# A change to a kernel

A Trainium2 kernel in Tile for eight cores. Each change is traced through the code before it is run; then its result is given, and at the end why.

## The inputs

From the reference program:

~~~python
kernel_name = 'mk_xattn_ffn_d1_seqx_r8_41d876'
~~~

The reference program's inputs, by name, type and shape, before any split over the cores:

~~~text
x: bfloat16 [4, 256, 256]
ctx_1024: bfloat16 [4, 256, 128]
L0_xattn_in_proj_w: bfloat16 [256, 128]
L0_xattn_conv_w: bfloat16 [256, 4]
L0_xattn_conv_b: bfloat16 [256]
L0_xattn_x_proj_w: bfloat16 [40, 256]
L0_xattn_dt_proj_w: bfloat16 [256, 8]
L0_xattn_dt_proj_b: bfloat16 [256]
L0_xattn_A_log: bfloat16 [256, 16]
L0_xattn_D: bfloat16 [256]
L0_ffn_wg: bfloat16 [8, 256]
L0_ffn_gate_w: bfloat16 [8, 256, 512]
L0_ffn_up_w: bfloat16 [8, 256, 512]
L0_ffn_down_w: bfloat16 [8, 512, 256]
L0_ffn_shared_gate_w: bfloat16 [256, 512]
L0_ffn_shared_up_w: bfloat16 [256, 512]
L0_ffn_shared_down_w: bfloat16 [512, 256]
~~~

## The kernel

This version passes the check below.

~~~python
import numpy as np
import ml_dtypes
import concourse.bass as bass
import concourse.tile as tile
from concourse import mybir
BF = mybir.dt.bfloat16
F32 = mybir.dt.float32
AF = mybir.ActivationFunctionType
ALU = mybir.AluOpType
GROUPS = [list(range(8))]
def input_shard_spec():
    return {
        "ctx_1024": (("core_b", "hbm"), None, None),
        "L0_xattn_dt_proj_w": ("core_a", None),
        "L0_xattn_dt_proj_b": ("core_a",),
        "L0_xattn_A_log": ("core_a", None),
        "L0_xattn_D": ("core_a",),
    }
def _consts():
    p = np.arange(128)
    m = np.arange(128)
    sel = (p[:, None, None] % 32 == 8 * np.arange(4)[None, :, None] + m[None, None, :] // 16)
    win = np.arange(248)[None, :] == 120 + m[:, None] // 16
    parts = [sel.reshape(128, 512), win]
    return np.concatenate([a.astype(np.float32) for a in parts], axis=1).astype(ml_dtypes.bfloat16)
def kernel(tc, ins, outs):
    nc = tc.nc
    x, ctx = ins["x"], ins["ctx_1024"]
    out = outs[0]
    c_sel = nc.inline_tensor(_consts(), name="kconst_b")
    with tc.sbuf_pool(name="c", bufs=1) as cp, tc.sbuf_pool(name="w", bufs=1) as wp, tc.sbuf_pool(
        name="s", bufs=1
    ) as sp, tc.psum_pool(name="pa", bufs=3) as pa, tc.psum_pool(name="pb", bufs=2) as pb, tc.psum_pool(
        name="pm", bufs=1
    ) as pm, tc.manual_schedule():
        body(tc, nc, ins, x, ctx, out, c_sel, cp, wp, sp, pa, pb, pm)
def body(tc, nc, ins, x, ctx, out, c_sel, cp, wp, sp, pa, pb, pm):
    V, S, G, T, Q = nc.vector, nc.scalar, nc.gpsimd, nc.tensor, nc.sync
    NU = 4
    cw = sp.tile([128, 2, 4], BF, name="cw")
    ipw = sp.tile([128, 2, 128], BF, name="ipw")
    ctxn = sp.tile([128, 2, 128], BF, name="ctxn")
    cvb = sp.tile([128, 2], BF, name="cvb")
    zr = sp.tile([128, 256], BF, name="zr")
    xk = [sp.tile([64, 256], BF, name=f"xk{c}") for c in range(2)]
    dtl = sp.tile([8, 256], BF, name="dtl")
    xbc = sp.tile([128, 2, 256], BF, name="xbc")
    dtw = sp.tile([128, 8], BF, name="dtw")
    alog = sp.tile([128, 16], BF, name="alog")
    dtb = sp.tile([128, 1], BF, name="dtb")
    dD = sp.tile([128, 1], BF, name="dD")
    wgn = sp.tile([8, 256], BF, name="wgn")
    csel = cp.tile([128, 760], BF, name="csel")
    ident = cp.tile([128, 128], BF, name="ident")
    id32 = cp.tile([128, 128], F32, name="id32")
    xpw = ins["L0_xattn_x_proj_w"]
    S.preload_act_table_set("silu_and_others")
    Q.dma_start(out=cw[:], in_=ins["L0_xattn_conv_w"].rearrange("(k p) d -> p k d", p=128))
    Q.dma_start(out=ipw[:], in_=ins["L0_xattn_in_proj_w"].rearrange("(k p) d -> p k d", p=128))
    Q.dma_start(out=ctxn[:], in_=ctx[0].rearrange("(k p) d -> p k d", p=128))
    Q.dma_start(out=dtl[:], in_=xpw[0:8, :])
    for i in range(2):
        Q.dma_start(
            out=xbc[:, i, :], in_=xpw[8 + 16 * i : 24 + 16 * i, :].unsqueeze(0).to_broadcast([8, 16, 256])
        )
    Q.dma_start(out=csel[:], in_=c_sel[:, :])
    Q.dma_start(out=wgn[:], in_=ins["L0_ffn_wg"][:, :])
    pid = nc.partition_id()
    h = pid // 4
    S.dma_start(out=zr[:], in_=x.rearrange("b l c -> (b l) c")[bass.ds((pid % 4) * 256 + (pid // 4) * 128, 128), :])
    for c in range(2):
        S.dma_start(out=xk[c][:], in_=x[:, bass.ds(pid * 16 + 128 * c, 16), :])
    G.memset(ident[:], 0.0)
    G.affine_select(
        out=ident[:], in_=ident[:], compare_op=ALU.not_equal, fill=1.0, base=0, pattern=[[-1, 128]],
        channel_multiplier=1,
    )
    G.dma_start(out=cvb[:], in_=ins["L0_xattn_conv_b"].rearrange("(k p) -> p k", p=128))
    G.dma_start(out=dtw[:], in_=ins["L0_xattn_dt_proj_w"][:, :])
    G.dma_start(out=dtb[:], in_=ins["L0_xattn_dt_proj_b"][:].unsqueeze(1))
    G.dma_start(out=alog[:], in_=ins["L0_xattn_A_log"][:, :])
    G.dma_start(out=dD[:], in_=ins["L0_xattn_D"][:].unsqueeze(1))
    sel = csel[:, 0:512]
    win = csel[:, 512:760]
    gw = wp.tile([128, 9, 2, 512], BF, name="gw")
    uw = wp.tile([128, 9, 2, 512], BF, name="uw")
    dw = wp.tile([128, 9, 4, 256], BF, name="dw")
    def load(t, n, pat, e0, e1):
        if e0 == 8:
            Q.dma_start(out=t[:, 8], in_=ins[f"L0_ffn_shared_{n}_w"].rearrange(pat[2:], p=128))
        else:
            Q.dma_start(out=t[:, e0:e1], in_=ins[f"L0_ffn_{n}_w"][e0:e1].rearrange(pat, p=128))
    GP, DP = "e (k p) i -> p e k i", "e (k p) i -> p e k i"
    GP1, DP1 = "  (k p) i -> p k i", "  (k p) i -> p k i"
    load(gw, "gate", GP1, 8, 9)
    load(uw, "up", GP1, 8, 9)
    for e in range(0, 8, 2):
        load(gw, "gate", GP, e, e + 2)
    for e in range(0, 6, 2):
        load(uw, "up", GP, e, e + 2)
    warm = cp.tile([128, 256], BF, name="warm")
    V.memset(warm[:], 0.0)
    pwm = pm.tile([128, 256], F32, name="pwm", tag="misc")
    def keep_warm(n):
        for _ in range(n):
            T.matmul(pwm[:], lhsT=warm[:, 0:128], rhs=warm[:], start=True, stop=True)
    keep_warm(9)
    ctxT = sp.tile([128, 259], BF, name="ctxT")
    V.memset(ctxT[:, 0:3], 0.0)
    dA = [[sp.tile([128, 4, 130], F32, name=f"dA{c}{q}") for q in range(NU)] for c in range(2)]
    dBu = [[sp.tile([128, 4, 130], BF, name=f"dBu{c}{q}") for q in range(NU)] for c in range(2)]
    hs = [[sp.tile([128, 4, 130], F32, name=f"hs{c}{q}") for q in range(NU)] for c in range(2)]
    hc = [[sp.tile([128, 4, 128], BF, name=f"hc{c}{q}") for q in range(NU)] for c in range(2)]
    dub = [[sp.tile([128, 4, 128], BF, name=f"dub{c}{q}") for q in range(NU)] for c in range(2)]
    eps = cp.tile([128, 1], F32, name="eps")
    nhalf = cp.tile([128, 1], F32, name="nhalf")
    V.memset(eps[:], 1e-5)
    V.memset(nhalf[:], -0.5)
    for c in range(2):
        for q in range(NU):
            V.memset(dA[c][q][:, :, 0:2], 0.0)
            V.memset(dBu[c][q][:, :, 0:2], 0.0)
    V.tensor_copy(id32[:], ident[:])
    cw32 = sp.tile([128, 4], F32, name="cw32")
    diag = sp.tile([128, 2, 4, 128], BF, name="diag")
    wk = sp.tile([128, 2, 4, 128], BF, name="wk")
    V.tensor_copy(cw32[:], cw[:, 1, :])
    for i, k in ((0, 0), (0, 1), (0, 2), (0, 3), (1, 0)):
        V.tensor_scalar(
            out=diag[:, i, k, :], in0=ident[:], scalar1=cw[:, i, k : k + 1], scalar2=None, op0=ALU.mult
        )
    for k in range(1, 4):
        S.activation(diag[:, 1, k, :], ident[:], AF.Copy, scale=cw32[:, k : k + 1])
    pw = [pa.tile([128, 512], F32, name="pw", tag="a") for _ in range(2)]
    T.matmul(pw[0][:], lhsT=ipw[:, 0, :], rhs=diag[:, 0].rearrange("p k e -> p (k e)"), start=True, stop=True)
    T.matmul(pw[1][:], lhsT=ipw[:, 1, :], rhs=diag[:, 1].rearrange("p k e -> p (k e)"), start=True, stop=True)
    pt = pb.tile([128, 2, 128], BF, name="pt", tag="b")
    for i in range(2):
        T.transpose(pt[:, i, :], ctxn[:, i, :], ident[:])
    ptd = pb.tile([8, 128], BF, name="ptd", tag="b")
    T.transpose(ptd[:], dtw[:], ident[:])
    wkf = wk[:].rearrange("p a k e -> p a (k e)")
    V.tensor_copy(wkf[:, 0, 0:256], pw[0][:, 0:256])
    S.copy(wkf[:, 0, 256:512], pw[0][:, 256:512])
    V.tensor_copy(ctxT[:, 3:259], pt[:].rearrange("p k d -> p (k d)"))
    S.copy(wkf[:, 1, 0:256], pw[1][:, 0:256])
    V.tensor_copy(wkf[:, 1, 256:512], pw[1][:, 256:512])
    dtwT = sp.tile([8, 128], BF, name="dtwT")
    V.tensor_copy(dtwT[:], ptd[:])
    pu = pa.tile([128, 2, 256], F32, name="pu", tag="a")
    for i in range(2):
        for k in range(4):
            T.matmul(pu[:, i, :], lhsT=wk[:, i, k, :], rhs=ctxT[:, k : k + 256], start=(k == 0), stop=(k == 3))
    u = sp.tile([128, 2, 256], BF, name="u")
    for i in range(2):
        S.activation(u[:, i, :], pu[:, i, :], AF.Silu, bias=cvb[:, i : i + 1])
    S.preload_act_table_set("natural_log_exp_and_others")
    pwd = pb.tile([128, 2, 128], F32, name="pwd", tag="b")
    for k in range(2):
        T.matmul(pwd[:, k, :], lhsT=dtl[:, k * 128 : (k + 1) * 128], rhs=dtwT[:], start=True, stop=True)
    ptb = pa.tile([128, 4, 128], BF, name="ptb", tag="a")
    for i in range(2):
        for k in range(2):
            T.transpose(ptb[:, 2 * i + k, :], xbc[:, i, k * 128 : (k + 1) * 128], ident[:])
    wdt = sp.tile([128, 2, 128], BF, name="wdt")
    V.tensor_copy(wdt[:], pwd[:])
    wbc = sp.tile([128, 2, 2, 128], BF, name="wbc")
    V.tensor_copy(wbc[:].rearrange("p a b c -> p (a b c)"), ptb[:].rearrange("p a b -> p (a b)"))
    A = sp.tile([128, 16], F32, name="A")
    S.activation(A[:], alog[:], AF.Exp)
    selA = sp.tile([128, 32, 16], BF, name="selA")
    um = sp.tile([128, 256], BF, name="um")
    pd = pb.tile([128, 256], F32, name="pd", tag="b")
    for k in range(2):
        T.matmul(pd[:], lhsT=wdt[:, k, :], rhs=u[:, k, :], start=(k == 0), stop=(k == 1))
    pbc = pa.tile([128, 2, 256], F32, name="pbc", tag="a")
    for i in range(2):
        for k in range(2):
            T.matmul(pbc[:, i, :], lhsT=wbc[:, i, k, :], rhs=u[:, k, :], start=(k == 0), stop=(k == 1))
    dm = sp.tile([128, 256], F32, name="dm")
    de = sp.tile([128, 256], F32, name="de")
    dl = sp.tile([128, 256], F32, name="dl")
    bc = sp.tile([128, 2, 256], BF, name="bc")
    delta = sp.tile([128, 256], BF, name="delta")
    du = sp.tile([128, 256], BF, name="du")
    CS = [slice(0, 128), slice(128, 256)]
    V.tensor_scalar(out=dm[:, CS[0]], in0=pd[:, CS[0]], scalar1=dtb[:], scalar2=40.0, op0=ALU.add, op1=ALU.min)
    V.tensor_copy(um[:], u[:].rearrange("p k l -> p (k l)")[:, bass.ds(h * 256, 256)])
    V.tensor_scalar(out=dm[:, CS[1]], in0=pd[:, CS[1]], scalar1=dtb[:], scalar2=40.0, op0=ALU.add, op1=ALU.min)
    S.activation(de[:, CS[0]], dm[:, CS[0]], AF.Exp)
    S.activation(dl[:, CS[0]], de[:, CS[0]], AF.Ln, bias=1.0)
    S.activation(de[:, CS[1]], dm[:, CS[1]], AF.Exp)
    S.activation(dl[:, CS[1]], de[:, CS[1]], AF.Ln, bias=1.0)
    V.tensor_tensor(
        selA[:], sel.rearrange("p (r n) -> p r n", n=16), A[:].unsqueeze(1).to_broadcast([128, 32, 16]), op=ALU.mult
    )
    V.tensor_copy(bc[:, 0, :], pbc[:, 0, :])
    for c in range(2):
        V.scalar_tensor_tensor(delta[:, CS[c]], pd[:, CS[c]], dtb[:], dl[:, CS[c]], op0=ALU.add, op1=ALU.max)
        V.tensor_tensor(du[:, CS[c]], delta[:, CS[c]], um[:, CS[c]], op=ALU.mult)
    units = [(c, q) for c in range(2) for q in range(NU)]
    def feed(c, q):
        cs = CS[c]
        qs = slice(32 * q, 32 * q + 32)
        pA = pa.tile([128, 4, 128], F32, name="pA", tag="a")
        pB = pb.tile([128, 4, 128], F32, name="pB", tag="b")
        for r in range(4):
            T.matmul(
                pA[:, r, :], lhsT=selA[qs, 8 * r : 8 * r + 8, :].rearrange("p a n -> p (a n)"), rhs=delta[qs, cs],
                start=True, stop=True,
            )
        for r in range(4):
            T.matmul(pB[:, r, :], lhsT=sel[qs, 128 * r : 128 * r + 128], rhs=du[qs, cs], start=True, stop=True)
        S.activation(dA[c][q][:, :, 2:130], pA[:], AF.Exp, scale=-1.0)
        if (c, q) == (0, 0):
            dub[0][0] = pB
        else:
            S.copy(dub[c][q][:], pB[:])
    def drive(c, q):
        V.tensor_tensor(
            dBu[c][q][:, :, 2:130], dub[c][q][:],
            bc[:, 0, CS[c]].unsqueeze(1).to_broadcast([128, 4, 128]), op=ALU.mult,
        )
    def scan(c, q):
        V.tensor_tensor_scan(
            hs[c][q][:].rearrange("p a l -> p (a l)"), dA[c][q][:].rearrange("p a l -> p (a l)"),
            dBu[c][q][:].rearrange("p a l -> p (a l)"), 0.0, op0=ALU.mult, op1=ALU.add,
        )
    def readout(c, q):
        if c == 0:
            G.tensor_copy(dBu[1][q][:, :, 1:2], hs[0][q][:, :, 129:130])
        G.tensor_tensor(
            hc[c][q][:], hs[c][q][:, :, 2:130], bc[:, 1, CS[c]].unsqueeze(1).to_broadcast([128, 4, 128]), op=ALU.mult
        )
    pys = {}
    def fold(c, q):
        if q == 0:
            pys[c] = pm.tile([128, 128], F32, name="py", tag="py")
            T.matmul(pys[c][:], lhsT=diagD[:], rhs=um[:, CS[c]], start=True, stop=False)
        for r in range(4):
            g = 4 * q + r
            T.matmul(
                pys[c][:], lhsT=win[:, 120 - 8 * g : 248 - 8 * g], rhs=hc[c][q][:, r, :], start=False, stop=(g == 15)
            )
    X = [sp.tile([128, 8, 16], F32, name=f"X{c}") for c in range(2)]
    F = [sp.tile([128, 4, 256], BF, name=f"F{c}") for c in range(2)]
    sz = sp.tile([128, 256], F32, name="sz")
    diagD = sp.tile([128, 128], BF, name="diagD")
    yg = [sp.tile([128, 128], F32, name=f"yg{c}") for c in range(2)]
    def gate(c):
        V.tensor_tensor(yg[c][:], pys[c][:], sz[:, CS[c]], op=ALU.mult)
    def exchange(c):
        with tc.collective(replica_groups=GROUPS, shared_outs=[X[c][:]], sems=1) as cc:
            (rs,) = cc.sems
            n = cc.remote_dma_broadcast_einops(
                X[c][:], yg[c][:], remote_sem=rs, rearrange="R p (S a) -> S p R a"
            )
            cc.wait_inc(rs, n, acquire=[X[c][:]])
    feed(0, 0)
    drive(0, 0)
    feed(0, 1)
    scan(0, 0)
    G.tensor_scalar(out=diagD[:], in0=ident[:], scalar1=dD[:], scalar2=None, op0=ALU.mult)
    V.tensor_copy(bc[:, 1, :], pbc[:, 1, :])
    readout(0, 0)
    feed(0, 2)
    drive(0, 1)
    drive(0, 2)
    scan(0, 1)
    feed(0, 3)
    zst = sp.tile([128, 6], F32, name="zst")
    zmv = sp.tile([128, 2], F32, name="zmv")
    V.bn_stats(zst[:], zr[:])
    V.bn_aggr(zmv[:], zst[:])
    zve = sp.tile([128, 1], F32, name="zve")
    zrs = sp.tile([128, 1], F32, name="zrs")
    G.tensor_tensor(zve[:], zmv[:, 1:2], eps[:], op=ALU.add)
    G.tensor_tensor(zrs[:], zve[:], nhalf[:], op=ALU.pow)
    readout(0, 1)
    drive(0, 3)
    scan(0, 2)
    readout(0, 2)
    zn = sp.tile([128, 256], F32, name="zn")
    V.tensor_scalar(out=zn[:], in0=zr[:], scalar1=zmv[:, 0:1], scalar2=zrs[:], op0=ALU.subtract, op1=ALU.mult)
    ze = sp.tile([128, 256], F32, name="ze")
    zl = sp.tile([128, 256], F32, name="zl")
    zs = sp.tile([128, 256], F32, name="zs")
    feed(1, 0)
    S.activation(ze[:], zn[:], AF.Exp, scale=-1.0)
    S.activation(zl[:], ze[:], AF.Ln, bias=1.0)
    S.activation(zs[:], zl[:], AF.Exp, scale=-1.0)
    fold(0, 0)
    scan(0, 3)
    V.tensor_tensor(sz[:], zn[:], zs[:], op=ALU.mult)
    readout(0, 3)
    feed(1, 1)
    fold(0, 1)
    fold(0, 2)
    drive(1, 0)
    scan(1, 0)
    drive(1, 1)
    feed(1, 2)
    pwg = pb.tile([128, 2, 8], BF, name="pwg", tag="b")
    for k in range(2):
        T.transpose(pwg[:, k, :], wgn[:, k * 128 : (k + 1) * 128], ident[0:8, 0:8])
    wgT = sp.tile([128, 2, 8], F32, name="wgT")
    fold(0, 3)
    gate(0)
    readout(1, 0)
    exchange(0)
    V.tensor_copy(wgT[:], pwg[:])
    V.memset(dw[0:1, 8, 0, 0:1], 0.0)
    load(uw, "up", GP, 6, 8)
    load(dw, "down", DP1, 8, 9)
    load(dw, "down", DP, 0, 2)
    load(dw, "down", DP, 2, 4)
    feed(1, 3)
    st = {}
    def ln_stats(c):
        ptx = pm.tile([64, 256], F32, name="ptx", tag="misc")
        Xk = X[c][:].rearrange("p (k b) a -> p k (b a)", k=2)
        for k in range(2):
            cols = slice(128 * k, 128 * k + 128)
            T.matmul(ptx[:, cols], lhsT=ident[0:64, 0:64], rhs=xk[c][:, cols], start=True, stop=False)
            T.matmul(ptx[:, cols], lhsT=Xk[:, k, :], rhs=id32[:], start=False, stop=True)
        Xb = sp.tile([128, 2, 64], BF, name=f"Xb{c}")
        G.tensor_copy(Xb[:], Xk)
        s6 = sp.tile([64, 6], F32, name=f"s6{c}")
        mv = sp.tile([64, 2], F32, name=f"mv{c}")
        V.bn_stats(s6[:], ptx[:])
        V.bn_aggr(mv[:], s6[:])
        rstd = sp.tile([64, 1], F32, name=f"rstd{c}")
        if c == 0:
            lv = sp.tile([64, 1], F32, name="lv")
            S.activation(lv[:], mv[:, 1:2], AF.Ln, bias=eps[0:64, :])
            S.activation(rstd[:], lv[:], AF.Exp, scale=-0.5)
            S.preload_act_table_set("silu_and_others")
        else:
            ve = sp.tile([64, 1], F32, name="ve")
            G.tensor_tensor(ve[:], mv[:, 1:2], eps[0:64, :], op=ALU.add)
            G.tensor_tensor(rstd[:], ve[:], nhalf[0:64, :], op=ALU.pow)
        st[c] = dict(ptx=ptx, Xb=Xb, mv=mv, rstd=rstd)
    def ln_apply(c):
        d = st[c]
        xt = sp.tile([64, 256], F32, name=f"xt{c}")
        V.tensor_scalar(
            out=xt[:], in0=d["ptx"][:], scalar1=d["mv"][:, 0:1], scalar2=d["rstd"][:], op0=ALU.subtract, op1=ALU.mult
        )
        pxh = pm.tile([128, 2, 64], F32, name="pxh", tag="misc")
        for k in range(2):
            T.transpose(pxh[:, k, :], xt[:, 128 * k : 128 * k + 128], id32[0:64, 0:64])
        d["xb"] = xb = sp.tile([128, 2, 64], BF, name=f"xb{c}")
        xh = sp.tile([128, 2, 64], F32, name=f"xh{c}")
        V.tensor_copy(xb[:], pxh[:])
        S.copy(xh[:], pxh[:])
        d["xtb"] = xtb = sp.tile([64, 256], BF, name=f"xtb{c}")
        G.tensor_copy(xtb[:], xt[:])
        pl = pm.tile([64, 8], F32, name="pl", tag="misc")
        d["pl"] = pl
        for k in range(2):
            T.matmul(pl[:], lhsT=xh[:, k, :], rhs=wgT[:, k, :], start=(k == 0), stop=(k == 1))
    def route(c):
        d = st[c]
        pl = d["pl"]
        lg = sp.tile([64, 8], F32, name=f"lg{c}")
        V.tensor_copy(lg[:], pl[:])
        m8 = sp.tile([64, 8], F32, name=f"m8{c}")
        V.max(m8[:], lg[:])
        nb = sp.tile([64, 1], F32, name=f"nb{c}")
        V.tensor_scalar(out=nb[:], in0=m8[:, 0:1], scalar1=m8[:, 1:2], scalar2=-0.5, op0=ALU.add, op1=ALU.mult)
        th = sp.tile([64, 8], F32, name=f"th{c}")
        S.activation(th[:], lg[:], AF.Tanh, bias=nb[:])
        mk = sp.tile([64, 8], F32, name=f"mk{c}")
        V.tensor_scalar(out=mk[:], in0=lg[:], scalar1=m8[:, 1:2], scalar2=0.5, op0=ALU.is_ge, op1=ALU.mult)
        we = sp.tile([64, 8], BF, name=f"we{c}")
        V.scalar_tensor_tensor(we[:], th[:], 1.0, mk[:], op0=ALU.add, op1=ALU.mult)
        wd = sp.tile([64, 8, 64], BF, name=f"wd{c}")
        d["wd"] = wd
        V.tensor_tensor(
            wd[:], ident[0:64, 0:64].unsqueeze(1).to_broadcast([64, 8, 64]),
            we[:].unsqueeze(2).to_broadcast([64, 8, 64]), op=ALU.mult,
        )
    def spread(c):
        d = st[c]
        d["xw"] = xw = sp.tile([128, 2, 8, 64], BF, name=f"xw{c}")
        for k in range(2):
            px = pb.tile([128, 8, 64], F32, name="px", tag="b")
            T.matmul(
                px[:].rearrange("p e t -> p (e t)"), lhsT=d["xtb"][:, 128 * k : 128 * k + 128],
                rhs=d["wd"][:].rearrange("p e t -> p (e t)"), start=True, stop=True,
            )
            if k == 0:
                S.copy(xw[:, k], px[:])
            else:
                V.tensor_copy(xw[:, k], px[:])
    SETS = ([8], [0, 1], [2, 3], [4, 5], [6, 7])
    def up(c, j, gate_side):
        d = st[c]
        es = SETS[j]
        ne = len(es)
        pool, tag, wt = (pa, "a", gw) if gate_side else (pb, "b", uw)
        p = pool.tile([128, 2, 4, 64], F32, name="ph", tag=tag)
        for i, e in enumerate(es):
            for f in range(4):
                for k in range(2):
                    xr = d["xb"][:, k, :] if gate_side or e == 8 else d["xw"][:, k, e, :]
                    T.matmul(
                        p[:, i, f, :], lhsT=wt[:, e, k, 128 * f : 128 * f + 128], rhs=xr, start=(k == 0), stop=(k == 1)
                    )
        if gate_side:
            d["sg", j] = sg = sp.tile([128, 2, 4, 64], BF, name=f"sg{c}{j}")
            S.activation(sg[:, 0:ne], p[:, 0:ne], AF.Silu)
        else:
            d["at", j] = at = sp.tile([128, 2, 4, 64], BF, name=f"at{c}{j}")
            V.tensor_tensor(at[:, 0:ne], d["sg", j][:, 0:ne], p[:, 0:ne], op=ALU.mult)
    def start_out(c):
        d = st[c]
        d["po"] = po = pm.tile([128, 128], F32, name="po", tag="po")
        for k in range(2):
            T.matmul(
                po[64 * k : 64 * k + 64, :], lhsT=d["Xb"][:, k, :], rhs=ident[:], start=True, stop=False,
                skip_group_check=True,
            )
            T.matmul(
                po[64 * k : 64 * k + 64, :], lhsT=ident[0:64, 0:64], rhs=xk[c][:, 128 * k : 128 * k + 128],
                start=False, stop=False, skip_group_check=True,
            )
    def down(c, j):
        d = st[c]
        po = d["po"]
        for i, e in enumerate(SETS[j]):
            for f in range(4):
                for k in range(2):
                    T.matmul(
                        po[64 * k : 64 * k + 64, :], lhsT=d["at", j][:, i, f, :],
                        rhs=dw[:, e, f, 128 * k : 128 * k + 128],
                        start=False, stop=(e == 7 and f == 3), skip_group_check=True,
                    )
    def finish(c):
        po = st[c]["po"]
        fo = sp.tile([128, 128], BF, name=f"fo{c}")
        V.tensor_copy(fo[:], po[:])
        with tc.collective(replica_groups=GROUPS, shared_outs=[F[c][:]], sems=1) as cc:
            (rs,) = cc.sems
            n = 0
            for k in range(2):
                n += cc.remote_dma_broadcast_einops(
                    F[c][:, :, 128 * k : 128 * k + 128], fo[64 * k : 64 * k + 64, :],
                    remote_sem=rs, repeat="R (b a) c -> S (R a) b c", sizes={"b": 4},
                )
            cc.wait_inc(rs, n, acquire=[F[c][:]])
        Q.dma_start(out=out[:, 128 * c : 128 * c + 128, :].rearrange("b p c -> p b c"), in_=F[c][:])
    scan(1, 1)
    fold(1, 0)
    drive(1, 2)
    readout(1, 1)
    scan(1, 2)
    drive(1, 3)
    ln_stats(0)
    readout(1, 2)
    scan(1, 3)
    fold(1, 1)
    readout(1, 3)
    ln_apply(0)
    up(0, 0, True)
    up(0, 0, False)
    up(0, 1, True)
    route(0)
    fold(1, 2)
    up(0, 2, True)
    fold(1, 3)
    gate(1)
    exchange(1)
    V.memset(dw[0:1, 4, 0, 0:1], 0.0)
    load(dw, "down", DP, 4, 6)
    load(dw, "down", DP, 6, 8)
    spread(0)
    up(0, 3, True)
    up(0, 1, False)
    up(0, 4, True)
    up(0, 2, False)
    ln_stats(1)
    up(0, 3, False)
    up(0, 4, False)
    ln_apply(1)
    start_out(0)
    for j in range(3):
        down(0, j)
    route(1)
    for j in range(3, 5):
        down(0, j)
    finish(0)
    spread(1)
    up(1, 0, True)
    up(1, 0, False)
    up(1, 1, True)
    up(1, 2, True)
    up(1, 1, False)
    up(1, 3, True)
    up(1, 2, False)
    up(1, 4, True)
    up(1, 3, False)
    up(1, 4, False)
    start_out(1)
    for j in range(5):
        down(1, j)
    finish(1)
~~~

## The check

Each version is built for the chip and then run in the instruction-level simulator with its race detector on. The run must end, and the outputs must be finite and agree with the reference within bounds. A version can fail by a data race, a semaphore race, a deadlock, NaN or inf, wrong values, a read of memory that it has not written, or a refusal by the build. The simulator fills memory that was never written with NaN and refuses most reads of bytes that still belong to an earlier tile. Tile gives a tile its slot at its first write; tiles of one tag take their slots in the order in which the code first writes them, while other ready work may be reordered; a deadlock over slots is found when the kernel is built.

## Change 1, to the kernel above

~~~diff
--- before.py
+++ after.py
@@ -54,6 +54,8 @@
     ident = cp.tile([128, 128], BF, name="ident")
     id32 = cp.tile([128, 128], F32, name="id32")
     xpw = ins["L0_xattn_x_proj_w"]
+    warm = cp.tile([128, 256], BF, name="warm")
+    V.memset(warm[:], 0.0)
     S.preload_act_table_set("silu_and_others")
     Q.dma_start(out=cw[:], in_=ins["L0_xattn_conv_w"].rearrange("(k p) d -> p k d", p=128))
     Q.dma_start(out=ipw[:], in_=ins["L0_xattn_in_proj_w"].rearrange("(k p) d -> p k d", p=128))
@@ -65,11 +67,10 @@
         )
     Q.dma_start(out=csel[:], in_=c_sel[:, :])
     Q.dma_start(out=wgn[:], in_=ins["L0_ffn_wg"][:, :])
-    pid = nc.partition_id()
-    h = pid // 4
-    S.dma_start(out=zr[:], in_=x.rearrange("b l c -> (b l) c")[bass.ds((pid % 4) * 256 + (pid // 4) * 128, 128), :])
+    pid = Q.partition_id()
+    Q.dma_start(out=zr[:], in_=x.rearrange("b l c -> (b l) c")[bass.ds((pid % 4) * 256 + (pid // 4) * 128, 128), :])
     for c in range(2):
-        S.dma_start(out=xk[c][:], in_=x[:, bass.ds(pid * 16 + 128 * c, 16), :])
+        Q.dma_start(out=xk[c][:], in_=x[:, bass.ds(pid * 16 + 128 * c, 16), :])
     G.memset(ident[:], 0.0)
     G.affine_select(
         out=ident[:], in_=ident[:], compare_op=ALU.not_equal, fill=1.0, base=0, pattern=[[-1, 128]],
@@ -98,13 +99,11 @@
         load(gw, "gate", GP, e, e + 2)
     for e in range(0, 6, 2):
         load(uw, "up", GP, e, e + 2)
-    warm = cp.tile([128, 256], BF, name="warm")
-    V.memset(warm[:], 0.0)
     pwm = pm.tile([128, 256], F32, name="pwm", tag="misc")
     def keep_warm(n):
         for _ in range(n):
             T.matmul(pwm[:], lhsT=warm[:, 0:128], rhs=warm[:], start=True, stop=True)
-    keep_warm(9)
+    keep_warm(11)
     ctxT = sp.tile([128, 259], BF, name="ctxT")
     V.memset(ctxT[:, 0:3], 0.0)
     dA = [[sp.tile([128, 4, 130], F32, name=f"dA{c}{q}") for q in range(NU)] for c in range(2)]
@@ -120,6 +119,8 @@
         for q in range(NU):
             V.memset(dA[c][q][:, :, 0:2], 0.0)
             V.memset(dBu[c][q][:, :, 0:2], 0.0)
+    vpid = V.partition_id()
+    h = vpid // 4
     V.tensor_copy(id32[:], ident[:])
     cw32 = sp.tile([128, 4], F32, name="cw32")
     diag = sp.tile([128, 2, 4, 128], BF, name="diag")
@@ -133,10 +134,11 @@
         S.activation(diag[:, 1, k, :], ident[:], AF.Copy, scale=cw32[:, k : k + 1])
     pw = [pa.tile([128, 512], F32, name="pw", tag="a") for _ in range(2)]
     T.matmul(pw[0][:], lhsT=ipw[:, 0, :], rhs=diag[:, 0].rearrange("p k e -> p (k e)"), start=True, stop=True)
-    T.matmul(pw[1][:], lhsT=ipw[:, 1, :], rhs=diag[:, 1].rearrange("p k e -> p (k e)"), start=True, stop=True)
     pt = pb.tile([128, 2, 128], BF, name="pt", tag="b")
     for i in range(2):
         T.transpose(pt[:, i, :], ctxn[:, i, :], ident[:])
+    keep_warm(1)
+    T.matmul(pw[1][:], lhsT=ipw[:, 1, :], rhs=diag[:, 1].rearrange("p k e -> p (k e)"), start=True, stop=True)
     ptd = pb.tile([8, 128], BF, name="ptd", tag="b")
     T.transpose(ptd[:], dtw[:], ident[:])
     wkf = wk[:].rearrange("p a k e -> p a (k e)")
@@ -155,6 +157,14 @@
     for i in range(2):
         S.activation(u[:, i, :], pu[:, i, :], AF.Silu, bias=cvb[:, i : i + 1])
     S.preload_act_table_set("natural_log_exp_and_others")
+    zst = sp.tile([128, 6], F32, name="zst")
+    zmv = sp.tile([128, 2], F32, name="zmv")
+    V.bn_stats(zst[:], zr[:])
+    V.bn_aggr(zmv[:], zst[:])
+    zve = sp.tile([128, 1], F32, name="zve")
+    zrs = sp.tile([128, 1], F32, name="zrs")
+    G.tensor_tensor(zve[:], zmv[:, 1:2], eps[:], op=ALU.add)
+    G.tensor_tensor(zrs[:], zve[:], nhalf[:], op=ALU.pow)
     pwd = pb.tile([128, 2, 128], F32, name="pwd", tag="b")
     for k in range(2):
         T.matmul(pwd[:, k, :], lhsT=dtl[:, k * 128 : (k + 1) * 128], rhs=dtwT[:], start=True, stop=True)
@@ -195,9 +205,13 @@
         selA[:], sel.rearrange("p (r n) -> p r n", n=16), A[:].unsqueeze(1).to_broadcast([128, 32, 16]), op=ALU.mult
     )
     V.tensor_copy(bc[:, 0, :], pbc[:, 0, :])
+    S.copy(bc[:, 1, :], pbc[:, 1, :])
     for c in range(2):
         V.scalar_tensor_tensor(delta[:, CS[c]], pd[:, CS[c]], dtb[:], dl[:, CS[c]], op0=ALU.add, op1=ALU.max)
         V.tensor_tensor(du[:, CS[c]], delta[:, CS[c]], um[:, CS[c]], op=ALU.mult)
+        if c == 0:
+            zn = sp.tile([128, 256], F32, name="zn")
+            V.tensor_scalar(out=zn[:], in0=zr[:], scalar1=zmv[:, 0:1], scalar2=zrs[:], op0=ALU.subtract, op1=ALU.mult)
     units = [(c, q) for c in range(2) for q in range(NU)]
     def feed(c, q):
         cs = CS[c]
@@ -261,27 +275,16 @@
     feed(0, 1)
     scan(0, 0)
     G.tensor_scalar(out=diagD[:], in0=ident[:], scalar1=dD[:], scalar2=None, op0=ALU.mult)
-    V.tensor_copy(bc[:, 1, :], pbc[:, 1, :])
     readout(0, 0)
     feed(0, 2)
     drive(0, 1)
     drive(0, 2)
     scan(0, 1)
     feed(0, 3)
-    zst = sp.tile([128, 6], F32, name="zst")
-    zmv = sp.tile([128, 2], F32, name="zmv")
-    V.bn_stats(zst[:], zr[:])
-    V.bn_aggr(zmv[:], zst[:])
-    zve = sp.tile([128, 1], F32, name="zve")
-    zrs = sp.tile([128, 1], F32, name="zrs")
-    G.tensor_tensor(zve[:], zmv[:, 1:2], eps[:], op=ALU.add)
-    G.tensor_tensor(zrs[:], zve[:], nhalf[:], op=ALU.pow)
     readout(0, 1)
     drive(0, 3)
     scan(0, 2)
     readout(0, 2)
-    zn = sp.tile([128, 256], F32, name="zn")
-    V.tensor_scalar(out=zn[:], in0=zr[:], scalar1=zmv[:, 0:1], scalar2=zrs[:], op0=ALU.subtract, op1=ALU.mult)
     ze = sp.tile([128, 256], F32, name="ze")
     zl = sp.tile([128, 256], F32, name="zl")
     zs = sp.tile([128, 256], F32, name="zs")
@@ -289,9 +292,9 @@
     S.activation(ze[:], zn[:], AF.Exp, scale=-1.0)
     S.activation(zl[:], ze[:], AF.Ln, bias=1.0)
     S.activation(zs[:], zl[:], AF.Exp, scale=-1.0)
+    G.tensor_tensor(sz[:], zn[:], zs[:], op=ALU.mult)
     fold(0, 0)
     scan(0, 3)
-    V.tensor_tensor(sz[:], zn[:], zs[:], op=ALU.mult)
     readout(0, 3)
     feed(1, 1)
     fold(0, 1)
@@ -306,14 +309,9 @@
     wgT = sp.tile([128, 2, 8], F32, name="wgT")
     fold(0, 3)
     gate(0)
+    exchange(0)
     readout(1, 0)
-    exchange(0)
     V.tensor_copy(wgT[:], pwg[:])
-    V.memset(dw[0:1, 8, 0, 0:1], 0.0)
-    load(uw, "up", GP, 6, 8)
-    load(dw, "down", DP1, 8, 9)
-    load(dw, "down", DP, 0, 2)
-    load(dw, "down", DP, 2, 4)
     feed(1, 3)
     st = {}
     def ln_stats(c):
@@ -325,6 +323,16 @@
             T.matmul(ptx[:, cols], lhsT=Xk[:, k, :], rhs=id32[:], start=False, stop=True)
         Xb = sp.tile([128, 2, 64], BF, name=f"Xb{c}")
         G.tensor_copy(Xb[:], Xk)
+        if c == 0:
+            G.memset(uw[0:1, 6, 0, 0:1], 0.0)
+            load(uw, "up", GP, 6, 8)
+            load(dw, "down", DP1, 8, 9)
+            load(dw, "down", DP, 0, 2)
+            load(dw, "down", DP, 2, 4)
+        else:
+            G.memset(dw[0:1, 4, 0, 0:1], 0.0)
+            load(dw, "down", DP, 4, 6)
+            load(dw, "down", DP, 6, 8)
         s6 = sp.tile([64, 6], F32, name=f"s6{c}")
         mv = sp.tile([64, 2], F32, name=f"mv{c}")
         V.bn_stats(s6[:], ptx[:])
@@ -350,15 +358,17 @@
         for k in range(2):
             T.transpose(pxh[:, k, :], xt[:, 128 * k : 128 * k + 128], id32[0:64, 0:64])
         d["xb"] = xb = sp.tile([128, 2, 64], BF, name=f"xb{c}")
-        xh = sp.tile([128, 2, 64], F32, name=f"xh{c}")
+        d["xh"] = xh = sp.tile([128, 2, 64], F32, name=f"xh{c}")
         V.tensor_copy(xb[:], pxh[:])
         S.copy(xh[:], pxh[:])
         d["xtb"] = xtb = sp.tile([64, 256], BF, name=f"xtb{c}")
         G.tensor_copy(xtb[:], xt[:])
+    def logits(c):
+        d = st[c]
         pl = pm.tile([64, 8], F32, name="pl", tag="misc")
         d["pl"] = pl
         for k in range(2):
-            T.matmul(pl[:], lhsT=xh[:, k, :], rhs=wgT[:, k, :], start=(k == 0), stop=(k == 1))
+            T.matmul(pl[:], lhsT=d["xh"][:, k, :], rhs=wgT[:, k, :], start=(k == 0), stop=(k == 1))
     def route(c):
         d = st[c]
         pl = d["pl"]
@@ -452,18 +462,21 @@
         Q.dma_start(out=out[:, 128 * c : 128 * c + 128, :].rearrange("b p c -> p b c"), in_=F[c][:])
     scan(1, 1)
     fold(1, 0)
+    keep_warm(6)
     drive(1, 2)
     readout(1, 1)
     scan(1, 2)
     drive(1, 3)
     ln_stats(0)
     readout(1, 2)
+    fold(1, 1)
+    keep_warm(6)
     scan(1, 3)
-    fold(1, 1)
     readout(1, 3)
     ln_apply(0)
     up(0, 0, True)
     up(0, 0, False)
+    logits(0)
     up(0, 1, True)
     route(0)
     fold(1, 2)
@@ -471,9 +484,6 @@
     fold(1, 3)
     gate(1)
     exchange(1)
-    V.memset(dw[0:1, 4, 0, 0:1], 0.0)
-    load(dw, "down", DP, 4, 6)
-    load(dw, "down", DP, 6, 8)
     spread(0)
     up(0, 3, True)
     up(0, 1, False)
@@ -482,17 +492,19 @@
     ln_stats(1)
     up(0, 3, False)
     up(0, 4, False)
+    start_out(0)
+    for j in range(2):
+        down(0, j)
     ln_apply(1)
-    start_out(0)
-    for j in range(3):
+    for j in range(2, 4):
         down(0, j)
+    logits(1)
     route(1)
-    for j in range(3, 5):
-        down(0, j)
+    down(0, 4)
     finish(0)
-    spread(1)
     up(1, 0, True)
     up(1, 0, False)
+    spread(1)
     up(1, 1, True)
     up(1, 2, True)
     up(1, 1, False)
~~~

### Trace

1. The hunks, in order.
 - `warm` and its memset move to the top.
 - `zr` and `xk` loads move from the S queue to the Q queue, with `pid = Q.partition_id()`.
 - `keep_warm(9)` becomes `keep_warm(11)`, writing `pwm` (pool `pm`, tag `misc`, one slot).
 - `vpid = V.partition_id()` and `h = vpid // 4` follow the V memsets.
 - The `pw[1]` matmul moves behind the `pt` transposes and a `keep_warm(1)`.
 - The `zst/zmv/zve/zrs` block moves before `pwd`; `zn` moves into the delta loop at `c == 0`.
 - `bc[:, 1, :]` is now written by `S.copy`, before the delta loop.
 - `sz` goes from V to G, before `fold(0, 0)`.
 - `exchange(0)` precedes `readout(1, 0)`.
 - The late weight loads move into `ln_stats`, behind G memsets of one element.
 - `logits(c)` is split from `ln_apply(c)`, with `d["xh"]`.
 - Two `keep_warm(6)` are added, one before `ln_stats(0)` and one after it.
 - `down(0, j)` is split 2/2/1; `spread(1)` follows `up(1, 0, False)`.

2. Names and registers. `pid` feeds only `bass.ds` on Q DMAs, and it is Q's own value. `h` is read only in `V.tensor_copy(um[:], ... bass.ds(h * 256, 256))`, on V. For core 5, `h` = 1, so columns 256:512 of the 512 are taken; for core 0, columns 0:256. For core 7, `zr` starts at row 3*256 + 128 = 896 and ends at 1024; `xk[1]` starts at 7*16 + 128 = 240 and ends at 256. These are the same bounds as before. Every use stays on the engine that owns the register.

3. Early z statistics. `zr` is written by the Q DMA, printed before `V.bn_stats(zst[:], zr[:])`. `eps` and `nhalf` are memset before the new place. `zrs` comes from G before `V.tensor_scalar(out=zn...)`. `zn` is bound at the first trip of the loop, in `body`'s own scope, and the activations that read it follow. Tile orders V against G through the tiles. `sz`, `zn` and `zs` are all [128, 256] F32 in SBUF, which G may read; the pool has named `sz` before that line, and `gate(0)` reads it later.

4. `S.copy(bc[:, 1, :], pbc[:, 1, :])`. Is this a bank conflict with `V.tensor_copy(bc[:, 0, :], pbc[:, 0, :])`? `pbc` is 2*256*4 = 2048 bytes, one bank, and the Trainium skill's PSUM page says that two readers on one bank and quadrant collide. Tile's tracker serializes two engines on one bank of a tensor, so the pair is ordered. ScalarE reads PSUM and writes BF16 to SBUF, which is legal. `readout(0, 0)` reads `bc[:, 1]` afterwards, and `pbc` is freed earlier than before.

5. PSUM order at the start. The tag `a` order is `pw0, pw1, pu, ptb, pbc`. `pw1` is now written after `pt`, which has tag `b`, so neither tag changes its own sequence. `keep_warm(1)` writes `pwm` while it still holds the `misc` slot. The operand `warm` was memset at the top.

6. `exchange(0)` before `readout(1, 0)`. `gate(0)` writes `yg[0]` first. Could the receive wait hold work that the peers need? The send needs `fold(0, 3)` and `gate(0)`, and those need readouts (0,0) to (0,3), all printed earlier. `readout(1, 0)` feeds only chunk 1. Every core sends before it needs the received `X[0]`, so no cycle forms.

7. Weight loads. `G.memset(uw[0:1, 6, 0, 0:1], 0.0)` follows `G.tensor_copy(Xb[:], Xk)`; `load(uw, "up", GP, 6, 8)` overwrites that element, and Tile orders this write-after-write. First reader: `up(0, 4, False)`, experts 6 and 7, later. `dw[8]`, `dw[0:2]` and `dw[2:4]` are loaded in `ln_stats(0)`; `dw[4:6]` and `dw[6:8]` in `ln_stats(1)`. `down(0, 0)` reads expert 8, `down(0, 1)` 0 and 1, `down(0, 2)` 2 and 3, `down(0, 3)` 4 and 5, `down(0, 4)` 6 and 7; all are printed after `ln_stats(1)`. The Q loads carry no cross-core obligation, so waiting on them cannot stall a peer.

8. Down split. `for j in range(2)`, `range(2, 4)`, then `down(0, 4)`: each j from 0 to 4 once, and `stop` falls on e == 7 in the last. `po` has its own tag, and `start_out(0)` comes first. The transposes and logits in between write `misc`, another bank, so they do not clear `po`'s bits.

9. `logits` and `spread`. `d["xh"]` is written by `S.copy` in `ln_apply(c)` before `logits(c)`, and `route(c)` reads `pl` after. `up(1, 0, ...)` uses expert 8, so `xr` is `d["xb"]`; `xw` is first needed by `up(1, 1, False)`, after `spread(1)`. The `sg` entry of each j is produced before its up side.

10. Slot order of `misc`, one slot: `pwm, ptx0, pxh0, pl0, ptx1, pxh1, pl1`. Each has its last reader before the next first write, except possibly `pwm`. The first `keep_warm(6)`, after `fold(1, 0)`, precedes `ptx0`. The second stands after `ln_stats(0)` and `fold(1, 1)` and still writes `pwm`. The first write of `ptx0`, `T.matmul(ptx[:, cols], lhsT=ident...)`, needs the slot, and the release of `pwm` depends on all its accessors, these six included.

11. Does that close a cycle? If PE's order were the printed order strictly, `ptx0` would wait on matmuls behind it on the same queue, a deadlock over the slot. The six matmuls read only `warm` and write only `pwm`; nothing of `ptx0` or `fold(1, 1)` feeds them. They are ready long before. The rule in the check holds first writes of one tag in order and lets other ready work be reordered, and these are not first writes. With that, the six go ahead of `ptx0`, `pwm` is released, and `ptx0` takes the slot. No wrong bytes are possible, since the slot is not given away before the release. What remains open is whether `tc.manual_schedule()` pins the order, which the printed lines do not show.

12. The rest of the placements have ordered writers and readers. The riskiest new access is the second `keep_warm(6)` on `pwm`; it closes by `T.matmul(pwm[:], lhsT=warm[:, 0:128], rhs=warm[:], ...)` having no input from the blocked work. Should the order be pinned, the build would report a deadlock before anything else. The forecast is a pass, with that deadlock as the main alternative.

Verdict before the run: it passes the check (chance of passing: 57 in 100).

### Result

The version deadlocked.

~~~text
concourse.bass_interp.DeadlockException: Deadlock detected!
Tile ptx_518 (needed by I-519, InstMatmult from kernel.py::322) is waiting for a slot of tag 'misc' of pool 'pm' (bufs=1); all of that tag's slots are held by pwm_168.
If the tiles on a line above must be live at the same time, raise bufs= for their tag or give some of them another tag.
Core 0, ins I-520, InstMatmult from kernel.py::323 deadlocked waiting for instruction I-519, InstMatmult from kernel.py::322 to start in instruction I-520
Core 0, ins I-521, InstMatmult from kernel.py::322 deadlocked waiting for instruction I-520, InstMatmult from kernel.py::323 to start in instruction I-521
Core 0, ins I-522, InstMatmult from kernel.py::323 deadlocked waiting for instruction I-520, InstMatmult from kernel.py::323 to start in instruction I-522
Core 0, ins I-522, InstMatmult from kernel.py::323 deadlocked waiting for instruction I-521, InstMatmult from kernel.py::322 to start in instruction I-522
Core 0, ins I-532, InstBNStats from kernel.py::338 deadlocked waiting for instruction I-520, InstMatmult from kernel.py::323 to complete in instruction I-532
Core 0, ins I-532, InstBNStats from kernel.py::338 deadlocked waiting for instruction I-522, InstMatmult from kernel.py::323 to complete in instruction I-532
Core 0, ins I-533, InstBNStatsAggregate from kernel.py::339 deadlocked waiting for instruction I-532, InstBNStats from kernel.py::338 to complete in instruction I-533
Core 0, ins I-536, InstActivation from kernel.py::343 deadlocked waiting for instruction I-533, InstBNStatsAggregate from kernel.py::339 to complete in instruction I-536
Core 0, ins I-537, InstActivation from kernel.py::344 deadlocked waiting for instruction I-536, InstActivation from kernel.py::343 to complete in instruction I-537
Core 0, ins I-538, InstLoadActFuncSet from kernel.py::345 deadlocked waiting for instruction I-537, InstActivatio
~~~

## Trying a fix

Steps 10 and 11 name this fault: I-519 waits for `misc`, bufs=1, held by `pwm_168`, whose last `keep_warm(6)` stands behind it on TensorE. The warm matmuls need a slot idle until they end; `po` is, before `start_out(0)`, and costs no bank and no moved line.

~~~diff
--- before.py
+++ after.py
@@ -100,5 +100,5 @@
     for e in range(0, 6, 2):
         load(uw, "up", GP, e, e + 2)
-    pwm = pm.tile([128, 256], F32, name="pwm", tag="misc")
+    pwm = pm.tile([128, 256], F32, name="pwm", tag="po")
     def keep_warm(n):
         for _ in range(n):
~~~

With `pwm` in `po`, `ptx0` is the first tile of `misc`, and all four `keep_warm` calls are printed before `start_out(0)` first writes `po`. The PSUM count stays at eight banks, and the `start=True` matmuls of `start_out` clear the bits in every quadrant. The later moves, the loads behind G memsets and the earlier `exchange(0)`, have not been run to the end and carry the remaining risk, which looks small. Chance of passing: 88 in 100.

The patched version passed the check.

The run confirms that `pwm` in tag `po` removes the deadlock and that the rest of change 1 passes with it; the patched version was not run on a chip. The patch cures the fault and gives up no part of the change and no bank. Moving the second `keep_warm(6)` before `ln_stats(0)` is another place to mend, untested, at the cost of its placement behind `fold(1, 1)`.

## Why change 1 failed

The deciding rule is that a tile keeps its slot until all its accessors are done, in a tag with one slot. That the six ready matmuls were not moved ahead of `ptx0` follows from the result; the body runs under `tc.manual_schedule()`. Before the change, `keep_warm(9)` was the only use of `pwm`, printed long before `ln_stats(0)`, so the slot was free in time.

On a chip. The build stops while the instructions are being ordered, so no program exists and nothing reaches a chip.

The trace in hindsight. Step 11 went wrong, and step 12 rests on it. Step 10 had found that the second `keep_warm(6)` "still writes `pwm`", and step 11 stated the exact cycle. It then closed it with "With that, the six go ahead of `ptx0`", assuming that being ready is enough to be moved forward. That other ready work may be reordered is a permission, not a promise. The printed `tc.manual_schedule()` around `body` pointed to an order kept on each engine. Step 11 saw that line and left it open.

Step 10's "except possibly `pwm`" was the real exception. The recounts that hold include the row ranges in step 2, the bank of 2048 bytes in step 4 and the tag `a` sequence in step 5. Step 7's reason that waiting on the Q loads "cannot stall a peer" is too strong: `finish(0)` sends only after `down(0, 4)`, which reads `dw[:, 6:8]`, so late loads can make the peers wait. They close no cycle, and the patched version passed with the same loads.

To carry over. When a change adds a late use of an old tile, find the tile that takes its slot next; in a tag with one slot it is the next tile of that tag. The old tile's last access must not wait behind the first write of that tile, either on the same engine's queue or through data. Under `tc.manual_schedule()`, do not count on ready matmuls being moved ahead of the one that waits for the slot.
